# A change to a kernel

A Trainium2 kernel in raw Bass. Each change is traced through the code before it is run; then its result is given, and at the end why.

## The inputs

From the reference program:

~~~python
kernel_name = 'mk_decoder_preln_d2_seqx_r8_2d64e8'
~~~

The reference program's inputs, by name, type and shape:

~~~text
x: float32 [32, 64, 128]
ctx_512: float32 [32, 64, 64]
itok_BxS2xS_0_7: int32 [32, 64, 64]
L0_attn_wq: float32 [128, 128]
L0_attn_bq: float32 [128]
L0_attn_wk: float32 [128, 128]
L0_attn_bk: float32 [128]
L0_attn_wv: float32 [128, 128]
L0_attn_bv: float32 [128]
L0_attn_wo: float32 [128, 128]
L0_attn_bo: float32 [128]
L0_xattn_Wq: float32 [128, 1024]
L0_xattn_Wk: float32 [64, 1024]
L0_xattn_Wv: float32 [64, 1024]
L0_xattn_Wo: float32 [1024, 128]
L0_xattn_bo: float32 [128]
L0_ffn_W1: float32 [128, 32]
L0_ffn_b1: float32 [32]
L0_ffn_W2: float32 [32, 8]
L0_ffn_b2: float32 [8]
L0_ffn_Wa: float32 [8, 128, 512]
L0_ffn_Wb: float32 [8, 512, 128]
L1_attn_Wq: float32 [128, 128]
L1_attn_Wk: float32 [128, 128]
L1_attn_Wv: float32 [128, 128]
L1_attn_Wo: float32 [128, 128]
L1_attn_norm_w: float32 [16]
L1_xattn_proj_in: float32 [8, 256, 128]
L1_xattn_proj_out: float32 [8, 128, 256]
L1_ffn_Wr: float32 [128, 16]
L1_ffn_br: float32 [16]
L1_ffn_W1: float32 [16, 128, 512]
L1_ffn_W3: float32 [16, 128, 512]
L1_ffn_W2: float32 [16, 512, 128]
L1_ffn_gamma: float32 [16, 128]
L1_ffn_beta: float32 [16, 128]
~~~

## The kernel

This version passes the check below. Parts that the changes do not touch are left out, as marked.

~~~python
from contextlib import ExitStack
import numpy as np
import concourse.bass as bass
from concourse import mybir
from concourse.alu_op_type import AluOpType as ALU
ACT = mybir.ActivationFunctionType
AX = mybir.AxisListType
F32 = mybir.dt.float32
I32 = mybir.dt.int32
U32 = mybir.dt.uint32
B, S, D = 32, 64, 128
P = 128
T = B * S // P
EPS = 1e-5
H0, DH0 = 16, 8
HX, DX = 16, 64
CD = 64
JX = HX * CD // P
E0, F0, K0, R0 = 8, 512, 3, 32
H1, D1 = 8, 16
EX, FX = 8, 256
E1, F1, K1 = 16, 512, 2
SLOTS = (K1 * B * S + E1 * (P - 1)) // P + 1
CONST_WIDTHS = [P, P + H0, H1, P, P, E1, SLOTS]
G = 4
class Signal:
    def __init__(self, sem, base, per=1, unit=1, credit=0):
        self.sem, self.base, self.per, self.unit, self.credit = sem, base, per, unit, credit
        self.item, self.k = None, 0
    def did(self, instruction, n):
        self.item, self.k = n, self.k + 1 if n == self.item else 1
        assert self.k <= self.per
        instruction.then_inc(self.sem, self.unit)
        return self.at(n, self.k)
    def at(self, n, k=None):
        if n < -self.credit:
            return None
        return self, n, (self.per if k is None else k)
class Line(Signal):
    def __init__(self, sem, unit=1):
        super().__init__(sem, 0, 1, unit)
        self.count = 0
    def did(self, instruction):
        self.count += 1
        return super().did(instruction, Item(self.count - 1))
    def all(self):
        return self.at(Item(self.count - 1))
class Alternating:
    def __init__(self, even, odd):
        self.pair = even, odd
    def did(self, instruction, n):
        return self.pair[n.c % 2].did(instruction, n.half())
    def at(self, n):
        return self.pair[n.c % 2].at(n.half())
class Signals:
    def __init__(self, nc, ctx):
        self.nc, self.ctx, self.made, self.used = nc, ctx, {}, {}
    def new(self, count, per=1, unit=1, credit=0, queue="own"):
        kept = self.made.setdefault((unit, queue), [])
        k = self.used.setdefault((unit, queue), 0)
        if k == len(kept):
            kept.append([self.ctx.enter_context(self.nc.semaphore(f"{queue}_{unit}_{k}")), 0])
        self.used[(unit, queue)] = k + 1
        if credit:
            self.nc.vector.sem_inc(kept[k][0], credit * per * unit)
        base = kept[k][1] + credit * per * unit
        kept[k][1] = base + count * per * unit
        return Signal(kept[k][0], base, per, unit, credit)
    def alternating(self, count, per=1, queue="own"):
        return Alternating(self.new(-(-count // 2), per, 16, queue=queue), self.new(count // 2, per, 16, queue=queue))
    def recycle(self):
        self.used = {}
class Item:
    def __init__(self, c, i=None, scale=0):
        self.c, self.i, self.scale = c, i, scale
    def __sub__(self, d):
        return Item(self.c - d, self.i, self.scale)
    def __add__(self, d):
        return self - -d
    def upto(self, last):
        return self if self.i is not None else Item(min(self.c, last))
    def half(self):
        return Item(self.c // 2, self.i, self.scale // 2)
    def __lt__(self, other):
        return self.c < other
    def __eq__(self, other):
        return other is not None and self.c == other.c and self.i is other.i
    def times(self, a, b=0):
        return self.c * a + b if self.i is None else self.i * (self.scale * a) + (self.c * a + b)
def after(engine, *marks):
    latest = {}
    for signal, n, k in filter(None, marks):
        reached = n.c * signal.per + k
        if signal not in latest or reached > latest[signal][0]:
            latest[signal] = reached, n
    for signal, (reached, n) in latest.items():
        u = signal.unit
        engine.wait_ge(signal.sem, n.times(signal.per * u, (reached - n.c * signal.per) * u + signal.base))
def pipeline(nc, count, steps, lead=0):
    depth = max(lag for lag, _ in steps)
    def at(m, parity, low=0, high=None):
        for lag, step in steps:
            if high is None or low <= m.c - lag < high:
                step(m - lag, (parity - lag) % 2)
    start = depth + 2
    passes = max(0, count - start) // 2
    for m in range(start):
        at(Item(m), m % 2, 0, count)
    if passes:
        with nc.Fori(0, passes) as i:
            for u in range(2):
                at(Item(start + u, i, 2), (start + u) % 2)
    for m in range(start + 2 * passes, count + depth):
        at(Item(m), m % 2, 0, count)
def build(nc, a, out, stages=6):
    a = dict(a)
    a["routes_w"] = nc.dram_tensor("routes_w", (B, E0), F32, kind="Internal").ap()
    for n in ("routed_rows", "expert_rows"):
        a[n] = nc.dram_tensor(n, (SLOTS * P, D), F32, kind="Internal").ap()
    ctx = ExitStack()
    with ctx:
        def sem(name):
            return ctx.enter_context(nc.semaphore(name))
        def sb(name, shape, dt=F32, at=None):
            return (at or ctx).enter_context(nc.sbuf_tensor(name, shape, dt))
        def twice(name, shape, dt=F32, at=None):
            return [sb(f"{name}{u}", shape, dt, at) for u in range(2)]
        PE, DVE, ACTE, POOL, SP = nc.tensor, nc.vector, nc.scalar, nc.gpsimd, nc.sync
        v = nc.vector
        signals = Signals(nc, ctx)
        new = signals.new
        bank = [ctx.enter_context(nc.psum_tensor(f"bank{k}", [P, 512], F32)) for k in range(8)]
        pe_line, dve_line, act_line, pool_line, sp_line = (Line(sem(f"{n}_line")) for n in ("pe", "dve", "act", "pool", "sp"))
        spare = sem("spare")
        def apart(engine, *marks):
            after(engine, *marks)
            engine.sem_inc(spare)
        def stage_end(keep=False):
            ends = [line.did(engine.drain()) for engine, line in
                    ((PE, pe_line), (DVE, dve_line), (ACTE, act_line), (POOL, pool_line))]
            for engine in (PE, DVE, ACTE, POOL, SP):
                after(engine, *ends)
            if not keep:
                signals.recycle()
        def chain(*instructions):
            for make in instructions:
                done = dve_line.did(make())
                after(DVE, done)
            return done
        def fill(dst, value):
            after(POOL, pool_line.all() if pool_line.count else None)
            return pool_line.did(nc.gpsimd.memset(dst, value))
        def loads(name):
            return Line(sem(name), 16)
        def load(line, dst, src, queue=SP):
            return line.did(queue.dma_start(dst, src))
        def row(src, parts=P):
            return src.rearrange("(o n) -> o n", o=1).to_broadcast([parts, src.shape[0]])
        X = sb("X", [P, T, D])
        HT = sb("HT", [P, T, P])
        consts = sb("consts", [P, a["consts"].shape[1]])
        at = iter(np.cumsum([0] + CONST_WIDTHS).tolist())
        ident, same_head0, head_of1, causal, before, ids, slot_start = (
            consts[:, c:c + w] for c, w in zip(at, CONST_WIDTHS))
        neghalf = sb("neghalf", [P, H1])
        hT = twice("hT", [P, P])
        o_tok, oT = twice("o_tok", [P, D]), twice("oT", [P, P])
        norm_sets = [tuple(twice(f"{name}_{k}_", [P, w]) for name, w in (("h", D), ("stat", 6), ("mv", 2), ("ve", 1), ("rstd", 1)))
                     for k in range(2)]
        pooled = sb("pooled", [P, B])
# ... lines 171 to 181 left out
        r_ld, a_ld, t_ld = loads("router_loaded"), loads("causal_weights_loaded"), loads("router1_loaded")
        first_ld, zones_ld, ens_ld = loads("first_loaded"), loads("zone_weights_loaded"), loads("ensemble_weights_loaded")
        experts_ld, narrow_ld = loads("expert_weights_loaded"), loads("expert_second_weights_loaded")
        out_st = loads("stored")
        x_view = a["x"].rearrange("b s d -> (b s) d").rearrange("(t p) d -> p t d", p=P)
        load(first_ld, X[:], x_view)
        load(first_ld, consts[:], a["consts"])
        neghalf_set = fill(neghalf[:], -0.5)
        class Norm:
            def __init__(self, turn_bank, keep=None, pool_step=None, count=T, buffers=0, sharing=None, credit=0):
                self.turn, self.keep, self.pool_step, self.sharing = turn_bank, keep, pool_step, sharing or (lambda n: None)
                self.h, self.stat, self.mv, self.ve, self.rstd = norm_sets[buffers]
                self.stats, self.root, self.normed = new(count, 3, credit=credit), new(count, credit=credit), new(count, credit=credit)
                self.turned, self.moved = new(count, credit=credit), new(count, credit=credit)
                self.added = new(count, credit=credit) if pool_step else None
            def measure(self, n, u, *ready):
                after(DVE, *ready, self.normed.at(n - 2), self.stats.at(n - 2))
                self.stats.did(v.bn_stats(self.stat[u][:], X[:, n.times(1), :]), n)
            def gather(self, n, u):
                apart(DVE, self.stats.at(n, 1), self.normed.at(n - 2))
                self.stats.did(v.bn_aggr(self.mv[u][:], self.stat[u][:]), n)
            def invert(self, n, u):
                after(DVE, self.stats.at(n, 2), self.root.at(n - 2))
                done = self.stats.did(v.tensor_scalar(self.ve[u][:], self.mv[u][:, 1:2], EPS, None, ALU.add), n)
                after(POOL, done, self.normed.at(n - 2))
                self.root.did(nc.gpsimd.tensor_tensor(self.rstd[u][:], self.ve[u][:], neghalf[:, 0:1], ALU.pow), n)
            def begin(self, n, u, *ready):
                self.measure(n, u, *ready)
                self.gather(n, u)
                self.invert(n, u)
            def finish(self, n, u, *read):
                after(DVE, self.root.at(n), self.stats.at(n), self.turned.at(n - 2), self.added.at(n - 2) if self.added else None)
                x, h = X[:, n.times(1), :], self.h[u]
                normed = self.normed.did(v.tensor_scalar(h[:], x, self.mv[u][:, 0:1], self.rstd[u][:, 0:1],
                                                         ALU.subtract, ALU.mult), n)
                if self.added:
                    after(POOL, normed)
                    self.added.did(self.pool_step(n, u, x, h[:]), n)
                after(PE, normed, self.moved.at(n - 1), self.sharing(n))
                turned = self.turned.did(nc.tensor.transpose(self.turn, h[:], ident), n)
                after(ACTE, turned, *read)
                dst = hT[u][:] if self.keep is None else self.keep[:, n.times(1), :]
                self.moved.did(nc.scalar.activation(dst, self.turn, ACT.Copy), n)
        w1 = ExitStack()
        wq0, wkv0, wo0 = sb("wq0", [P, D], at=w1), sb("wkv0", [P, 2 * D], at=w1), sb("wo0", [P, D], at=w1)
        bq0, bkv0, bo0 = sb("bq0", [P, 1], at=w1), sb("bkv0", [1, 2 * D], at=w1), sb("bo0", [P, D], at=w1)
        load(first_ld, wq0[:], a["L0_attn_wq"])
        load(first_ld, wkv0[:, 0:D], a["L0_attn_wk"])
        load(first_ld, wkv0[:, D:2 * D], a["L0_attn_wv"])
        load(first_ld, wo0[:], a["L0_attn_wo"], ACTE)
        load(first_ld, bq0[:], a["L0_attn_bq"].rearrange("(n o) -> n o", o=1), ACTE)
        load(first_ld, bkv0[:, 0:D], row(a["L0_attn_bk"], 1), ACTE)
        load(first_ld, bkv0[:, D:2 * D], row(a["L0_attn_bv"], 1), ACTE)
        load(first_ld, bo0[:], row(a["L0_attn_bo"]), ACTE)
        wqk = sb("wqk", [P, JX, P], at=w1)
        wvo = sb("wvo", [P, JX, D], at=w1)
        box = sb("box", [P, D], at=w1)
        ones_row = sb("ones_row", [1, P], at=w1)
        q_exps, q_pos, qf, k_exps, k_pos, kf = (twice(n, [P, P], at=w1) for n in ("q_exps", "q_pos", "qf", "k_exps", "k_pos", "kf"))
        vones, kvsum = (twice(n, [P, 2, D + H0], at=w1) for n in ("vones", "kvsum"))
        den = twice("den", [P, H0], at=w1)
        w1a = ExitStack()
        wqT = sb("wqT", [P, JX, P], at=w1a)
        wkT = sb("wkT", [P, JX, P], at=w1a)
        wvT = sb("wvT", [P, JX, P], at=w1a)
        wox = sb("wox", [P, JX, D], at=w1a)
        cx_ld = loads("cross_weights_loaded")
        fill(wkT[:], 0.0)
        zeroed = fill(wvT[:], 0.0)
        load(cx_ld, wqT[:], a["L0_xattn_WqT"].rearrange("(j p) n -> p j n", p=P))
        load(cx_ld, wox[:], a["L0_xattn_Wo"].rearrange("(j p) n -> p j n", p=P))
        load(cx_ld, box[:], row(a["L0_xattn_bo"]))
        after(SP, zeroed)
        for w, name in ((wkT, "L0_xattn_WkT"), (wvT, "L0_xattn_WvT")):
            src = a[name].rearrange("(j g p) n -> g p j n", g=2, p=DX)
            for g in range(2):
                load(cx_ld, w[g * DX:(g + 1) * DX, :, g * CD:(g + 1) * CD], src[g])
        load(r_ld, rw1[:], a["L0_ffn_W1"])
        load(r_ld, rw2[:], a["L0_ffn_W2"])
        load(r_ld, rb1[:], a["L0_ffn_b1"].rearrange("(n o) -> n o", o=1))
        load(r_ld, rb2[:], row(a["L0_ffn_b2"], B))
        load(a_ld, wqk1[:, 0, :], a["L1_attn_WqT"])
        load(a_ld, wqk1[:, 1, :], a["L1_attn_WkT"])
        load(a_ld, wv1[:], a["L1_attn_WvT"])
        load(a_ld, wo1[:], a["L1_attn_WoT"])
        for k in range(H1):
            load(a_ld, nw1[k * D1:(k + 1) * D1, :], a["L1_attn_norm_w"].rearrange("(n o) -> n o", o=1))
        load(t_ld, wr[:], a["L1_ffn_Wr"])
        load(t_ld, br[:], row(a["L1_ffn_br"]))
        load(zones_ld, wza, a["L0_ffn_Wa"].rearrange("e d f -> d e f"))
        load(zones_ld, wzb.rearrange("p e c d -> p (e c) d"), a["L0_ffn_Wb"].rearrange("e (c p) d -> p (e c) d", p=P))
        load(ens_ld, wpi[:], a["proj_inT"])
        load(ens_ld, wpo[:].rearrange("p e c i -> p (e c) i"), a["proj_outT"].rearrange("e (c p) i -> p (e c) i", p=P))
        load(experts_ld, w13[:, :, 0:F1], a["L1_ffn_W1"].rearrange("e d f -> d e f"))
        load(experts_ld, w13[:, :, F1:], a["L1_ffn_W3"].rearrange("e d f -> d e f"))
        fill(ones_row[:], 1.0)
        for u in range(2):
            fill(vones[u][:], 0.0)
            fill(vones[u][0:S, 0, D:], 1.0)
            fill(vones[u][S:P, 1, D:], 1.0)
        for engine in (PE, DVE, ACTE, POOL):
            after(engine, pool_line.all(), first_ld.all())
        norm = Norm(bank[0][:, 0:P], pool_step=lambda n, u, x, h: nc.gpsimd.tensor_tensor(x, x, bo0[:], ALU.add))
        made, q_read, kv_read, q_mapped, k_mapped = new(T, 2), new(T, 2), new(T, 4), new(T), new(T)
        sums_made, sums_masked, applied, divided = new(T), new(T), new(T), new(T, 3)
        o_turned, o_moved, projected, streamed = new(T), new(T), new(T), new(T)
        def attn_project(n, u):
            after(PE, norm.moved.at(n), q_read.at(n - 1), kv_read.at(n - 1))
            q = made.did(nc.tensor.matmul(bank[1][:, 0:P], wq0[:], hT[u][:], start=True, stop=True), n)
            nc.tensor.matmul(bank[2][:, 0:2 * D], ones_row[:], bkv0[:], start=True, stop=False)
            kv = made.did(nc.tensor.matmul(bank[2][:, 0:2 * D], hT[u][:], wkv0[:], start=False, stop=True), n)
            after(ACTE, q, q_mapped.at(n - 2))
            q_read.did(nc.scalar.activation(q_exps[u][:], bank[1][:, 0:P], ACT.Exp, bias=bq0[:, 0:1]), n)
            q_read.did(nc.scalar.activation(q_pos[u][:], bank[1][:, 0:P], ACT.Relu, bias=bq0[:, 0:1]), n)
            after(ACTE, kv, k_mapped.at(n - 2))
            kv_read.did(nc.scalar.activation(k_exps[u][:], bank[2][:, 0:D], ACT.Exp), n)
            kv_read.did(nc.scalar.activation(k_pos[u][:], bank[2][:, 0:D], ACT.Relu), n)
            after(ACTE, sums_made.at(n - 2))
            for half, slot in ((slice(0, S), 0), (slice(S, P), 1)):
                kv_read.did(nc.scalar.activation(vones[u][half, slot, 0:D], bank[2][half, D:2 * D], ACT.Copy), n)
        def attn_map(n, u):
            for mapped, read, exps, pos, dst, before_ in ((q_mapped, q_read.at(n), q_exps, q_pos, qf, applied.at(n - 2)),
                                                          (k_mapped, kv_read.at(n, 2), k_exps, k_pos, kf, sums_made.at(n - 2))):
                after(DVE, read, before_)
                mapped.did(v.scalar_tensor_tensor(out=dst[u][:], in0=exps[u][:], scalar=1.0, in1=pos[u][:],
                                                  op0=ALU.min, op1=ALU.add), n)
        def attn_sums(n, u):
            after(PE, k_mapped.at(n), kv_read.at(n), sums_masked.at(n - 1))
            sums_made.did(nc.tensor.matmul(bank[3][:, 0:2 * (D + H0)], kf[u][:], vones[u][:].rearrange("p a d -> p (a d)"),
                                           start=True, stop=True), n)
        def attn_mask(n, u):
            after(DVE, sums_made.at(n), applied.at(n - 2))
            sums_masked.did(v.tensor_tensor(
                kvsum[u][:], bank[3][:, 0:2 * (D + H0)].rearrange("p (a d) -> p a d", a=2),
                same_head0.unsqueeze(1).to_broadcast([P, 2, D + H0]), ALU.mult), n)
        def attn_apply(n, u):
            after(PE, sums_masked.at(n), q_mapped.at(n), divided.at(n - 1))
            for b in range(2):
                m = nc.tensor.matmul(bank[4][b * S:b * S + S, 0:D + H0], qf[u][:, b * S:b * S + S], kvsum[u][:, b, :],
                                     start=True, stop=True)
            applied.did(m, n)
        def attn_guard(n, u):
            after(DVE, applied.at(n), divided.at(n - 2), o_turned.at(n - 2))
            divided.did(v.tensor_scalar(den[u][:], bank[4][:, D:D + H0], 1e-6, None, ALU.add), n)
        def attn_invert(n, u):
            after(DVE, divided.at(n, 1))
            divided.did(v.reciprocal(den[u][:], den[u][:]), n)
        def attn_divide(n, u):
            after(DVE, divided.at(n, 2))
            divided.did(v.tensor_tensor(
                o_tok[u][:].rearrange("p (h e) -> p h e", h=H0), bank[4][:, 0:D].rearrange("p (h e) -> p h e", h=H0),
                den[u][:].unsqueeze(2).to_broadcast([P, H0, DH0]), ALU.mult), n)
        def attn_turn(n, u):
            after(PE, divided.at(n), o_moved.at(n - 1))
            m = o_turned.did(nc.tensor.transpose(bank[5][:, 0:P], o_tok[u][:], ident), n)
            after(ACTE, m, projected.at(n - 2))
            o_moved.did(nc.scalar.activation(oT[u][:], bank[5][:, 0:P], ACT.Copy), n)
        def attn_out(n, u):
            after(PE, o_moved.at(n), streamed.at(n - 1))
            projected.did(nc.tensor.matmul(bank[6][:, 0:P], oT[u][:], wo0[:], start=True, stop=True), n)
        def attn_stream(n, u):
            after(DVE, projected.at(n), norm.added.at(n))
            x = X[:, n.times(1), :]
            streamed.did(v.tensor_tensor(x, x, bank[6][:, 0:P], ALU.add), n)
        nc.scalar.preload_act_table(ACT.Exp)
        pipeline(nc, T, [(1, lambda n, u: norm.finish(n, u, made.at(n - 2))), (2, attn_project), (4, attn_apply), (3, attn_sums),
                         (0, norm.measure), (6, attn_out), (5, attn_turn), (4, attn_guard), (0, norm.gather), (4, attn_invert),
                         (0, norm.invert), (4, attn_divide), (6, attn_stream), (3, attn_mask), (2, attn_map)])
        stage_end()
        after(PE, cx_ld.all())
        for j in range(JX):
            quarter = slice((j % 4) * P, (j % 4 + 1) * P)
            nc.tensor.matmul(bank[j // 4][:, quarter], wqT[:, j, :], wkT[:, j, :], start=True, stop=True)
            m = nc.tensor.matmul(bank[2 + j // 4][:, quarter], wvT[:, j, :], wox[:, j, :], start=True, stop=True)
        m = pe_line.did(m)
        after(DVE, m)
        after(ACTE, m)
        for k in range(2):
            fours = slice(4 * k, 4 * k + 4)
            dve_line.did(v.tensor_copy(wqk[:, fours, :], bank[k][:].rearrange("p (j n) -> p j n", j=4)))
            act_line.did(nc.scalar.activation(wvo[:, fours, :], bank[2 + k][:].rearrange("p (j n) -> p j n", j=4), ACT.Copy))
        stage_end()
        w1a.close()
        if stages >= 2:
            w2 = ExitStack()
            qx = twice("qx", [P, JX, P], at=w2)
            pr = twice("pr", [P, HX, S], at=w2)
            prT = twice("prT", [P, JX, P], at=w2)
            ov = twice("ov", [P, JX, P], at=w2)
            ctxT = twice("ctxT", [P, 2, P], at=w2)
            ctxd = twice("ctxd", [P, 2, P], at=w2)
            top, tot = twice("top", [P, HX], at=w2), twice("tot", [P, HX], at=w2)
            for u in range(2):
                fill(ctxT[u][:], 0.0)
                fill(ctxd[u][:], 0.0)
            after(SP, pool_line.all())
            keys_in, vals_in = signals.alternating(T, 2, "keys"), signals.alternating(T, 2, "keys")
            norm = Norm(bank[6][:, 0:P], pool_step=lambda n, u, x, h: nc.gpsimd.tensor_tensor(x, x, box[:], ALU.add),
                        sharing=lambda n: zone_norm.moved.at(n - ZONE_LAG))
            zone_norm = Norm(bank[6][:, P:2 * P], keep=HT, buffers=1, sharing=lambda n: norm.moved.at((n + (ZONE_LAG - 1)).upto(T - 1)),
                             pool_step=lambda n, u, x, h: nc.gpsimd.tensor_tensor(x, x, h, ALU.add))
            ZONE_LAG = 5
            summed_tokens = new(T)
            queried, q_moved = new(T, 2), new(T, 2)
            scored, shifted, raised = new(T, 2), new(T, 4), new(T, 2)
            summed, shared = new(T, 4), new(T, 2)
            p_turned, p_moved, mixed, mix_moved = new(T, 2), new(T, 2), new(T, 2), new(T, 2)
            projected, streamed = new(T), new(T)
            def keys_load(n, u):
                after(SP, scored.at(n - 2))
                for g in range(2):
                    d = slice(g * S, (g + 1) * S)
                    keys_in.did(SP.dma_start(ctxT[u][d, :, d], a["ctxT"][bass.ds(n.times(2), 2)].rearrange("b c m -> c b m")), n)
            def values_load(n, u):
                after(SP, mixed.at(n - 2))
                for g in range(2):
                    d = slice(g * S, (g + 1) * S)
                    vals_in.did(SP.dma_start(ctxd[u][d, :, d], a["ctx_512"][bass.ds(n.times(2), 2)].rearrange("b m c -> m b c")), n)
            def cross_query(n, u):
                after(PE, norm.moved.at(n), q_moved.at(n - 1))
                for k in range(2):
                    for j in range(4):
                        m = nc.tensor.matmul(bank[k][:, j * P:(j + 1) * P], wqk[:, 4 * k + j, :], hT[u][:], start=True, stop=True)
                    m = queried.did(m, n)
                    after(ACTE, m, scored.at(n - 2))
                    q_moved.did(nc.scalar.activation(qx[u][:, 4 * k:4 * k + 4, :], bank[k][:].rearrange("p (j n) -> p j n", j=4), ACT.Copy), n)
            def cross_score(n, u):
                after(PE, q_moved.at(n), keys_in.at(n), shifted.at(n - 1))
                for k in range(2):
                    for j in range(4):
                        for b in range(2):
                            m = nc.tensor.matmul(bank[2 + k][b * S:(b + 1) * S, j * P:(j + 1) * P],
                                                 qx[u][:, 4 * k + j, b * S:(b + 1) * S], ctxT[u][:, b, :], start=True, stop=True)
                    heads = slice(8 * k, 8 * k + 8)
                    s = bank[2 + k][:].rearrange("p (h m) -> p h m", h=8)
                    after(DVE, scored.did(m, n), p_turned.at(n - 2))
                    after(DVE, shifted.did(v.tensor_reduce(top[u][:, heads], s, AX.X, ALU.max), n))
                    m = shifted.did(v.tensor_tensor(pr[u][:, heads, :], s, top[u][:, heads].unsqueeze(2).to_broadcast([P, 8, S]),
                                                    ALU.subtract), n)
                    after(ACTE, m)
                    raised.did(nc.scalar.activation(pr[u][:, heads, :], pr[u][:, heads, :], ACT.Exp, scale=DX ** -0.5), n)
            def cross_share(n, u):
                for k in range(2):
                    heads = slice(8 * k, 8 * k + 8)
                    after(DVE, raised.at(n, k + 1), shared.at(n - 2))
                    after(DVE, summed.did(v.tensor_reduce(tot[u][:, heads], pr[u][:, heads, :], AX.X, ALU.add), n))
                    m = summed.did(v.reciprocal(tot[u][:, heads], tot[u][:, heads]), n)
                    after(POOL, m)
                    shared.did(nc.gpsimd.tensor_tensor(pr[u][:, heads, :], pr[u][:, heads, :],
                                                       tot[u][:, heads].unsqueeze(2).to_broadcast([P, 8, S]), ALU.mult), n)
            def cross_turn(n, u):
                for k in range(2):
                    after(PE, shared.at(n, k + 1), mix_moved.at(n - 1))
                    for j in range(4 * k, 4 * k + 4):
                        m = nc.tensor.transpose(bank[4 + k][:, (j % 4) * P:(j % 4 + 1) * P],
                                                pr[u][:, 2 * j:2 * j + 2, :].rearrange("p h m -> p (h m)"), ident)
                    after(ACTE, p_turned.did(m, n), mixed.at(n - 2))
                    p_moved.did(nc.scalar.activation(prT[u][:, 4 * k:4 * k + 4, :],
                                                     bank[4 + k][:].rearrange("p (j n) -> p j n", j=4), ACT.Copy), n)
            def cross_mix(n, u):
                after(PE, p_moved.at(n), vals_in.at(n))
                for b in range(2):
                    m = mixed.did(nc.tensor.matmul(bank[4 + b][:], ctxd[u][:, b, :], prT[u][:, :, b * S:(b + 1) * S],
                                                   start=True, stop=True), n)
                    after(ACTE, m, projected.at(n - 2))
                    mix_moved.did(nc.scalar.activation(ov[u][:, :, b * S:(b + 1) * S],
                                                       bank[4 + b][:].rearrange("p (j n) -> p j n", j=JX), ACT.Copy), n)
            def cross_out(n, u):
                after(PE, mix_moved.at(n), streamed.at(n - 1))
                for j in range(JX):
                    m = nc.tensor.matmul(bank[7][:, 0:D], ov[u][:, j, :], wvo[:, j, :], start=(j == 0), stop=(j == JX - 1))
                after(DVE, projected.did(m, n), norm.added.at(n))
                x = X[:, n.times(1), :]
                streamed.did(v.tensor_tensor(x, x, bank[7][:, 0:D], ALU.add), n)
            def zone_sum(n, u):
                after(DVE, zone_norm.moved.at(n))
                summed_tokens.did(v.tensor_reduce(pooled[:, bass.ds(n.times(2), 2)],
                                                  HT[:, n.times(1), :].rearrange("p (b n) -> p b n", b=2), AX.X, ALU.add), n)
            pipeline(nc, T, [(0, keys_load), (2, values_load), (3, cross_turn),
                             (1, lambda n, u: norm.finish(n, u, queried.at(n - 2))), (ZONE_LAG, zone_norm.finish),
                             (0, norm.measure), (4, lambda n, u: zone_norm.measure(n, u, streamed.at(n))),
                             (0, norm.gather), (4, zone_norm.gather), (0, norm.invert), (4, zone_norm.invert),
                             (2, cross_score), (2, cross_share), (3, cross_mix), (1, cross_query), (ZONE_LAG, zone_sum),
                             (3, cross_out)])
            stage_end()
            w2.close()
        w1.close()
        def experts(count, chunks, w_up, w_down, hid, gate, gelu, beside=None):
            ups, outs = bank[0:4], bank[4:6]
# ... lines 471 to 476 left out
            def widen(g, e, n):
                tokens = HT[:, bass.ds(g * G, G), :]
                for c in range(chunks):
                    up = ups[(e * chunks + c) % len(ups)]
                    act_reads = bool(gelu) or c % 2 == 0
                    after(PE, (by_act if act_reads else by_dve).at(n - back, c + 1 if gelu else None))
                    m = widened.did(nc.tensor.matmul(up[:], w_up[:, e, c * P:(c + 1) * P], tokens, start=True, stop=True), n)
                    dst = hid[e % 2][:, c, :]
                    if act_reads:
                        after(ACTE, m)
                        by_act.did(nc.scalar.activation(dst, up[:], gelu or ACT.Relu), n)
                    else:
                        after(DVE, m)
                        by_dve.did(v.tensor_scalar(dst, up[:], 0.0, None, ALU.max), n)
            def narrow(g, e, n):
                after(PE, by_act.at(n), None if gelu else by_dve.at(n), streamed.at(n - 2))
                o = outs[e % 2]
                for j in range(G):
                    for c in range(chunks):
                        m = nc.tensor.matmul(o[:, j * P:(j + 1) * P], hid[e % 2][:, c, j * P:(j + 1) * P], w_down[:, e, c, :],
                                             start=(c == 0), stop=(c == chunks - 1))
                after(DVE, narrowed.did(m, n), streamed.at(n - 1))
                for j in range(G):
                    x = X[:, g * G + j, :]
                    streamed.did(v.scalar_tensor_tensor(out=x, in0=o[:, j * P:(j + 1) * P], scalar=gate[:, g * G + j, e:e + 1],
                                                        in1=x, op0=ALU.mult, op1=ALU.add), n)
            with nc.Fori(0, T // G) as g:
                for e in range(count + 1):
# ... lines 505 to 518 left out
        if stages >= 3:
# ... lines 520 to 525 left out
            zone_w = sb("zone_w", [P, T, E0], at=w3)
            ghid = twice("ghid", [P, F0 // P, G * P], at=w3)
            after(PE, r_ld.all())
            m = pe_line.did(nc.tensor.matmul(bank[6][0:R0, 0:B], rw1[:], pooled[:], start=True, stop=True))
            after(ACTE, m, r_ld.all())
            m = act_line.did(nc.scalar.activation(rh[:], bank[6][0:R0, 0:B], ACT.Tanh, bias=rb1[:, 0:1], scale=1.0 / S))
            after(PE, m)
            m = pe_line.did(nc.tensor.matmul(bank[7][0:B, 0:E0], rh[:], rw2[:], start=True, stop=True))
            after(DVE, m, r_ld.all())
            m = chain(lambda: v.tensor_tensor(prob[:], bank[7][0:B, 0:E0], rb2[:], ALU.add),
                      lambda: v.tensor_reduce(one[:], prob[:], AX.X, ALU.max),
                      lambda: v.tensor_scalar(prob[:], prob[:], one[:, 0:1], None, ALU.subtract))
            after(ACTE, m)
            after(DVE, act_line.did(nc.scalar.activation(prob[:], prob[:], ACT.Exp)))
            nc.scalar.preload_act_table(ACT.Gelu_apprx_tanh)
            chain(lambda: v.tensor_reduce(one[:], prob[:], AX.X, ALU.add),
                  lambda: v.reciprocal(one[:], one[:]),
                  lambda: v.tensor_scalar(prob[:], prob[:], one[:, 0:1], None, ALU.mult),
                  lambda: v.max(best[:], prob[:]),
                  lambda: v.max_index(best_at[:], best[:], prob[:]),
                  lambda: v.tensor_copy(best_atf[:], best_at[:]),
                  lambda: v.tensor_reduce(one[:], best[:, 0:K0], AX.X, ALU.add),
                  lambda: v.reciprocal(one[:], one[:]),
                  lambda: v.tensor_scalar(best[:], best[:], one[:, 0:1], None, ALU.mult))
            for k in range(K0):
                dst = zone_b if k == 0 else picked0
                m = chain(lambda: v.tensor_scalar(dst[:], ids[0:B, 0:E0], best_atf[:, k:k + 1], best[:, k:k + 1],
                                                  ALU.is_equal, ALU.mult))
                if k > 0:
                    m = chain(lambda: v.tensor_tensor(zone_b[:], zone_b[:], picked0[:], ALU.add))
# ... lines 556 to 558 left out
            for g in range(2):
                load(routes_ld, zone_w[g * S:(g + 1) * S, :, :],
                     a["routes_w"].rearrange("(o t g) k -> g o t k", o=1, g=2)[g].to_broadcast([S, T, E0]))
        if stages >= 3:
            after(DVE, g_ld.all())
# ... lines 564 to 567 left out
            def make_gate(g, e, n):
                tiles = bass.ds(g * G, G)
                after(DVE, gates.at(n - 1))
                after(DVE, gates.did(v.scalar_tensor_tensor(out=picked[:], in0=chosen[:, tiles, :], scalar=float(e),
                                                            in1=weight[:, tiles, :], op0=ALU.is_equal, op1=ALU.mult), n))
                gates.did(v.tensor_reduce(gate[:, tiles, e:e + 1], picked[:], AX.X, ALU.add), n)
            experts(E0, F0 // P, wza, wzb, ghid, zone_w, ACT.Gelu_apprx_tanh, make_gate)
            stage_end()
            load(narrow_ld, w2e, a["L1_ffn_W2"].rearrange("e (c p) d -> p (e c) d", p=P))
        if stages >= 4:
            w4 = ExitStack()
            kT, qT = twice("kT", [P, P], at=w4), twice("qT", [P, P], at=w4)
            qh = twice("qh", [P, H1, P], at=w4)
            sm = twice("sm", [P, H1, P], at=w4)
            v1, o17 = twice("v1_", [P, H1, D1 + 1], at=w4), twice("o17_", [P, H1, D1 + 1], at=w4)
            dn, sq, on = twice("dn", [P, H1], at=w4), twice("sq", [P, H1, D1], at=w4), twice("on", [P, H1, D1], at=w4)
            for u in range(2):
                fill(v1[u][:], 1.0)
            after(DVE, a_ld.all())
            m = chain(lambda: v.tensor_scalar(wo1[:], wo1[:], nw1[:, 0:1], None, ALU.mult))
            for engine in (PE, ACTE, DVE):
                after(engine, a_ld.all(), pool_line.all(), m)
            W17 = H1 * (D1 + 1)
            PER_BANK = 3
            norm = Norm(bank[0][:, 0:P], sharing=lambda n: ens_norm.moved.at(n - ENS_LAG))
            ens_norm = Norm(bank[0][:, P:2 * P], keep=HT, buffers=1, sharing=lambda n: norm.moved.at((n + (ENS_LAG - 1)).upto(T - 1)))
            ENS_LAG = 5
            qkv_made, qkv_moved, spread = new(T), new(T, 3), new(T)
            scored, masked = new(T, 2), new(T, 2)
            mixed, taken = new(T), new(T, H1)
            divided, rooted, normed = new(T, 6), new(T), new(T)
            o_turned, o_moved, projected, streamed = new(T), new(T), new(T), new(T)
            def causal_project(n, u):
                after(PE, norm.moved.at(n), qkv_moved.at(n - 1))
                nc.tensor.matmul(bank[1][:, 0:P], wqk1[:, 0, :], hT[u][:], start=True, stop=True)
                nc.tensor.matmul(bank[1][:, P:2 * P], wqk1[:, 1, :], hT[u][:], start=True, stop=True)
                m = qkv_made.did(nc.tensor.matmul(bank[1][:, 2 * P:3 * P], hT[u][:], wv1[:], start=True, stop=True), n)
                after(ACTE, m, spread.at(n - 2), scored.at(n - 2), mixed.at(n - 2))
                q = qkv_moved.did(nc.scalar.activation(qT[u][:], bank[1][:, 0:P], ACT.Copy), n)
                qkv_moved.did(nc.scalar.activation(kT[u][:], bank[1][:, P:2 * P], ACT.Copy), n)
                qkv_moved.did(nc.scalar.activation(v1[u][:, :, 0:D1], bank[1][:, 2 * P:3 * P].rearrange("p (h d) -> p h d", h=H1),
                                                   ACT.Copy), n)
                after(POOL, q, scored.at(n - 2))
                spread.did(nc.gpsimd.tensor_tensor(qh[u][:], qT[u][:].unsqueeze(1).to_broadcast([P, H1, P]),
                                                   head_of1.unsqueeze(2).to_broadcast([P, H1, P]), ALU.mult), n)
            def causal_score(n, u):
                after(PE, spread.at(n), qkv_moved.at(n), masked.at(n - 1))
                for k in range(2):
                    m = scored.did(nc.tensor.matmul(bank[2 + k][:], kT[u][:], qh[u][:, 4 * k:4 * k + 4, :].rearrange("p h n -> p (h n)"),
                                                    start=True, stop=True), n)
                    after(DVE, m, mixed.at(n - 2))
                    masked.did(v.tensor_tensor(sm[u][:, 4 * k:4 * k + 4, :], bank[2 + k][:].rearrange("p (h n) -> p h n", h=4),
                                               causal.unsqueeze(1).to_broadcast([P, 4, P]), ALU.mult), n)
            def causal_mix(n, u):
                after(PE, masked.at(n), taken.at(n - 1))
                places = [(bank[4 + hd // PER_BANK], hd % PER_BANK) for hd in range(H1)]
                for hd, (bk, r) in enumerate(places):
                    m = nc.tensor.matmul(bk[:, r * W17:(r + 1) * W17], sm[u][:, hd, :], v1[u][:].rearrange("p h d -> p (h d)"),
                                         start=True, stop=True)
                after(DVE, mixed.did(m, n), divided.at(n - 2))
                for hd, (bk, r) in enumerate(places):
                    c = r * W17 + hd * (D1 + 1)
                    taken.did(v.tensor_copy(o17[u][:, hd, :], bk[:, c:c + D1 + 1]), n)
            def causal_divide(n, u):
                row_sum = o17[u][:, :, D1]
                wide_dn = dn[u][:].unsqueeze(2).to_broadcast([P, H1, D1])
                after(DVE, taken.at(n), normed.at(n - 2), o_turned.at(n - 2))
                for make in (
                    lambda: v.scalar_tensor_tensor(out=dn[u][:], in0=row_sum, scalar=-1.0, in1=row_sum, op0=ALU.mult, op1=ALU.max),
                    lambda: v.tensor_scalar(dn[u][:], dn[u][:], 1.0, None, ALU.max),
                    lambda: v.reciprocal(dn[u][:], dn[u][:]),
                    lambda: v.tensor_tensor(on[u][:], o17[u][:, :, 0:D1], wide_dn, ALU.mult),
                    lambda: v.tensor_tensor(sq[u][:], on[u][:], on[u][:], ALU.mult),
                    lambda: v.tensor_reduce(dn[u][:], sq[u][:], AX.X, ALU.add)):
                    m = divided.did(make(), n)
                    after(DVE, m)
            def causal_root(n, u):
                after(DVE, divided.at(n))
                m = rooted_in.did(v.tensor_scalar(dn[u][:], dn[u][:], 1.0 / D1, EPS, ALU.mult, ALU.add), n)
                after(POOL, m)
                rooted.did(nc.gpsimd.tensor_tensor(dn[u][:], dn[u][:], neghalf[:, 0:H1], ALU.pow), n)
            rooted_in = new(T)
            def causal_turn(n, u):
                after(DVE, rooted.at(n))
                m = normed.did(v.tensor_tensor(on[u][:], on[u][:], dn[u][:].unsqueeze(2).to_broadcast([P, H1, D1]), ALU.mult), n)
                after(PE, m, streamed.at(n - 1))
                m = o_turned.did(nc.tensor.transpose(bank[7][:, 0:P], on[u][:].rearrange("p h d -> p (h d)"), ident), n)
                after(ACTE, m, projected.at(n - 2))
                o_moved.did(nc.scalar.activation(oT[u][:], bank[7][:, 0:P], ACT.Copy), n)
            def causal_out(n, u):
                after(PE, o_moved.at(n))
                m = projected.did(nc.tensor.matmul(bank[7][:, P:2 * P], oT[u][:], wo1[:], start=True, stop=True), n)
                after(DVE, m)
                x = X[:, n.times(1), :]
                streamed.did(v.tensor_tensor(x, x, bank[7][:, P:2 * P], ALU.add), n)
# ... lines 663 to 694 left out
            def score(n, u):
                after(PE, norm.moved.at(n), kept.at(n - 1))
                m = scored.did(nc.tensor.matmul(bank[6][:, 0:E1], hT[u][:], wr[:], start=True, stop=True), n)
                after(ACTE, m)
                kept.did(nc.scalar.activation(lg[:, n.times(1), :], bank[6][:, 0:E1], ACT.Copy), n)
# ... lines 700 to 780 left out
            def dispatch(n, u):
                for engine in (DVE, ACTE):
                    after(engine, sent_rows.at(n))
                m1_ = placed.did(v.tensor_copy(row_at[u][:], where[:, n.times(1), :]), n)
                m2_ = copied.did(nc.scalar.activation(sent_row[u][:], Hn[:, n.times(1), :], ACT.Copy), n)
                apart(POOL, m1_, m2_)
                for k in range(K1):
                    sent_rows.did(nc.gpsimd.indirect_dma_start(
                        a["routed_rows"], bass.IndirectOffsetOnAxis(ap=row_at[u][:, k:k + 1], axis=0), sent_row[u][:], None), n + 2)
# ... lines 790 to 804 left out
            def expert_of(engine, n):
                return engine.value_load(slot_e[0:1, bass.ds(n.times(1), 1)], min_val=0, max_val=E1 - 1)
            def slot_load(n, u):
                after(SP, x_turned.at(n - 2))
                rows_in.did(SP.dma_start(xg[u][:], a["routed_rows"][bass.ds(n.times(P), P), :]), n)
            def slot_affine(n, u):
                e = expert_of(SP, n)
                after(SP, scaled.at(n - 2))
                affine_in.did(SP.dma_start(gb[u][:], a["gamma_beta"][bass.ds(e, 1), :].to_broadcast([P, 2 * D])), n)
            def slot_turn(n, u):
                after(PE, rows_in.at(n), x_moved.at(n - 1))
                m = x_turned.did(nc.tensor.transpose(bank[7][:, 0:P], xg[u][:], ident), n)
                after(ACTE, m, widened.at(n - 2))
                x_moved.did(nc.scalar.activation(hT[u][:], bank[7][:, 0:P], ACT.Copy), n)
            def slot_widen(n, u):
                e = expert_of(PE, n)
                after(PE, x_moved.at(n), gated.at(n - 2), product.at(n - 2))
                up1, up3 = bank[2 * u], bank[2 * u + 1]
                m1_ = widened.did(nc.tensor.matmul(up1[:], hT[u][:], w13[:, e, 0:F1], start=True, stop=True), n)
                m3_ = widened.did(nc.tensor.matmul(up3[:], hT[u][:], w13[:, e, F1:2 * F1], start=True, stop=True), n)
                after(ACTE, m1_, p_turned.at(n - 2))
                m = gated.did(nc.scalar.activation(silu[u][:], up1[:], ACT.Silu), n)
                after(DVE, m, m3_)
                product.did(v.tensor_tensor(silu[u][:], silu[u][:], up3[:], ALU.mult), n)
            def slot_turn_hidden(n, u):
                after(PE, product.at(n), p_moved.at(n - 1))
                for c in range(F1 // P):
                    m = nc.tensor.transpose(bank[4][:, c * P:(c + 1) * P], silu[u][:, c * P:(c + 1) * P], ident)
                after(ACTE, p_turned.did(m, n), narrowed.at(n - 2))
                p_moved.did(nc.scalar.activation(prodT[u][:], bank[4][:].rearrange("p (c n) -> p c n", c=F1 // P), ACT.Copy), n)
# ... lines 835 to 846 left out
            def slot_finish(n, u):
                after(DVE, rooted.at(n), y_out.at(n - 2))
                m = normed.did(v.tensor_scalar(yn[u][:], bank[5 + u][:, 0:D], mv[u][:, 0:1], rstd[u][:, 0:1],
                                               ALU.subtract, ALU.mult), n)
                after(POOL, m, affine_in.at(n))
                after(POOL, scaled.did(nc.gpsimd.tensor_tensor(yn[u][:], yn[u][:], gb[u][:, 0:D], ALU.mult), n))
                scaled.did(nc.gpsimd.tensor_tensor(yn[u][:], yn[u][:], gb[u][:, D:2 * D], ALU.add), n)
            def slot_store(n, u):
                after(SP, scaled.at(n))
                y_out.did(SP.dma_start(a["expert_rows"][bass.ds(n.times(P), P), :], yn[u][:]), n)
# ... lines 857 to 867 left out
            def fetch(n, u):
                after(DVE, got_rows.at(n - 2))
                m = placed.did(v.tensor_copy(row_at[u][:], where[:, n.times(1), :]), n)
                apart(POOL, m, taken.at(n - 2))
                for k in range(K1):
                    got_rows.did(nc.gpsimd.indirect_dma_start(
                        got[k][u][:], None, a["expert_rows"], bass.IndirectOffsetOnAxis(ap=row_at[u][:, k:k + 1], axis=0)), n)
            def combine(n, u):
                after(DVE, got_rows.at(n))
                x = X[:, n.times(1), :]
                for k, w in enumerate((m1, m2)):
                    m = taken.did(v.scalar_tensor_tensor(out=x, in0=got[k][u][:], scalar=w[:, bass.ds(n.times(1), 1)],
                                                         in1=x, op0=ALU.mult, op1=ALU.add), n)
                    after(DVE, m)
                after(SP, m)
                stored.did(SP.dma_start(o_view[bass.ds(n.times(P), P), :], x), n)
# ... lines 884 to 895 left out
def constants():
    r, c = np.arange(P)[:, None], np.arange(P)[None, :]
    masks = [r == c, np.concatenate([r // DH0 == c // DH0, r // DH0 == c[:, :H0]], axis=1), r // D1 == c[:, :H1],
             (r // S == c // S) & (c >= r), r < c,
             c[:, :E1] + 0 * r, P * c[:, :SLOTS] + 0 * r]
    return np.concatenate([m.astype(np.float32) for m in masks], axis=1)
# ... lines 902 to 915 left out
def kernel(**inputs):
    import concourse.bacc as bacc
    from concourse.bass_utils import run_bass_kernel_spmd
    arrays = lay_out(inputs)
    nc = bacc.Bacc("TRN2", target_bir_lowering=False, num_devices=1)
    args = {n: nc.dram_tensor(f"in_{n}", v.shape, mybir.dt.from_np(v.dtype), kind="ExternalInput").ap()
            for n, v in arrays.items()}
    build(nc, args, nc.dram_tensor("out_x", (B, S, D), F32, kind="ExternalOutput").ap())
    r = run_bass_kernel_spmd(nc, [{f"in_{n}": v for n, v in arrays.items()}], core_ids=[0])
    return r.results[0]["out_x"]
~~~

## The check

Each version is built for the chip and then run in the instruction-level simulator with its race detector on. The run must end, and the outputs must be finite and agree with the reference within bounds. A version can fail by a data race, a semaphore race, a deadlock, NaN or inf, wrong values, a read of memory that it has not written, or a refusal by the build. The simulator fills memory that was never written with NaN and refuses most reads of bytes that still belong to an earlier tile. The race detector takes semaphore waits and drains, with what follows from them, as order. Queue order serves between TensorE's matmuls and transposes, except in the row-tile case below; on another engine it does not order a compute instruction's write after an earlier compute instruction's read, whatever the distance. It also counts as data races, when nothing orders them, two engines on one PSUM bank and 32-partition quadrant, reads included; two matmuls from different row tiles of one tiling mode into one bank and quadrant; and two Pool instructions in which different Q7 cores both read or both write the same 16 partitions, the cores being counted from each operand's start partition. A wait on an engine's compute instruction covers its earlier compute instructions. Most reads of SBUF or PSUM bytes last written under another tensor's name are refused, padding included.

## Change 1, to the kernel above

~~~diff
--- before.py
+++ after.py
@@ -224,21 +224,21 @@
                 self.moved.did(nc.scalar.activation(dst, self.turn, ACT.Copy), n)
         w1 = ExitStack()
         wq0, wkv0, wo0 = sb("wq0", [P, D], at=w1), sb("wkv0", [P, 2 * D], at=w1), sb("wo0", [P, D], at=w1)
-        bq0, bkv0, bo0 = sb("bq0", [P, 1], at=w1), sb("bkv0", [1, 2 * D], at=w1), sb("bo0", [P, D], at=w1)
+        bq0, bkv0, bo0 = sb("bq0", [P, 1], at=w1), sb("bkv0", [P, 2 * D], at=w1), sb("bo0", [P, D], at=w1)
         load(first_ld, wq0[:], a["L0_attn_wq"])
         load(first_ld, wkv0[:, 0:D], a["L0_attn_wk"])
         load(first_ld, wkv0[:, D:2 * D], a["L0_attn_wv"])
         load(first_ld, wo0[:], a["L0_attn_wo"], ACTE)
         load(first_ld, bq0[:], a["L0_attn_bq"].rearrange("(n o) -> n o", o=1), ACTE)
-        load(first_ld, bkv0[:, 0:D], row(a["L0_attn_bk"], 1), ACTE)
-        load(first_ld, bkv0[:, D:2 * D], row(a["L0_attn_bv"], 1), ACTE)
+        load(first_ld, bkv0[:, 0:D], row(a["L0_attn_bk"]), ACTE)
+        load(first_ld, bkv0[:, D:2 * D], row(a["L0_attn_bv"]), ACTE)
         load(first_ld, bo0[:], row(a["L0_attn_bo"]), ACTE)
         wqk = sb("wqk", [P, JX, P], at=w1)
         wvo = sb("wvo", [P, JX, D], at=w1)
         box = sb("box", [P, D], at=w1)
-        ones_row = sb("ones_row", [1, P], at=w1)
         q_exps, q_pos, qf, k_exps, k_pos, kf = (twice(n, [P, P], at=w1) for n in ("q_exps", "q_pos", "qf", "k_exps", "k_pos", "kf"))
-        vones, kvsum = (twice(n, [P, 2, D + H0], at=w1) for n in ("vones", "kvsum"))
+        kvb = twice("kvb", [P, 2 * D + H0], at=w1)
+        kvsum = twice("kvsum", [P, 2, D + H0], at=w1)
         den = twice("den", [P, H0], at=w1)
         w1a = ExitStack()
         wqT = sb("wqT", [P, JX, P], at=w1a)
@@ -274,41 +274,39 @@
         load(ens_ld, wpo[:].rearrange("p e c i -> p (e c) i"), a["proj_outT"].rearrange("e (c p) i -> p (e c) i", p=P))
         load(experts_ld, w13[:, :, 0:F1], a["L1_ffn_W1"].rearrange("e d f -> d e f"))
         load(experts_ld, w13[:, :, F1:], a["L1_ffn_W3"].rearrange("e d f -> d e f"))
-        fill(ones_row[:], 1.0)
         for u in range(2):
-            fill(vones[u][:], 0.0)
-            fill(vones[u][0:S, 0, D:], 1.0)
-            fill(vones[u][S:P, 1, D:], 1.0)
+            fill(kvb[u][:, 2 * D:], 1.0)
         for engine in (PE, DVE, ACTE, POOL):
             after(engine, pool_line.all(), first_ld.all())
         norm = Norm(bank[0][:, 0:P], pool_step=lambda n, u, x, h: nc.gpsimd.tensor_tensor(x, x, bo0[:], ALU.add))
-        made, q_read, kv_read, q_mapped, k_mapped = new(T, 2), new(T, 2), new(T, 4), new(T), new(T)
+        made, q_read, biased, k_read, q_mapped, k_mapped = new(T, 2), new(T, 2), new(T), new(T, 2), new(T), new(T)
         sums_made, sums_masked, applied, divided = new(T), new(T), new(T), new(T, 3)
         o_turned, o_moved, projected, streamed = new(T), new(T), new(T), new(T)
         def attn_project(n, u):
-            after(PE, norm.moved.at(n), q_read.at(n - 1), kv_read.at(n - 1))
-            q = made.did(nc.tensor.matmul(bank[1][:, 0:P], wq0[:], hT[u][:], start=True, stop=True), n)
-            nc.tensor.matmul(bank[2][:, 0:2 * D], ones_row[:], bkv0[:], start=True, stop=False)
-            kv = made.did(nc.tensor.matmul(bank[2][:, 0:2 * D], hT[u][:], wkv0[:], start=False, stop=True), n)
-            after(ACTE, q, q_mapped.at(n - 2))
+            after(PE, norm.moved.at(n), q_read.at(n - 1), biased.at(n - 1))
+            made.did(nc.tensor.matmul(bank[1][:, 0:P], wq0[:], hT[u][:], start=True, stop=True), n)
+            made.did(nc.tensor.matmul(bank[2][:, 0:2 * D], hT[u][:], wkv0[:], start=True, stop=True), n)
+        def attn_exps(n, u):
+            after(ACTE, made.at(n, 1), q_mapped.at(n - 2))
             q_read.did(nc.scalar.activation(q_exps[u][:], bank[1][:, 0:P], ACT.Exp, bias=bq0[:, 0:1]), n)
             q_read.did(nc.scalar.activation(q_pos[u][:], bank[1][:, 0:P], ACT.Relu, bias=bq0[:, 0:1]), n)
-            after(ACTE, kv, k_mapped.at(n - 2))
-            kv_read.did(nc.scalar.activation(k_exps[u][:], bank[2][:, 0:D], ACT.Exp), n)
-            kv_read.did(nc.scalar.activation(k_pos[u][:], bank[2][:, 0:D], ACT.Relu), n)
-            after(ACTE, sums_made.at(n - 2))
-            for half, slot in ((slice(0, S), 0), (slice(S, P), 1)):
-                kv_read.did(nc.scalar.activation(vones[u][half, slot, 0:D], bank[2][half, D:2 * D], ACT.Copy), n)
+            after(DVE, made.at(n), k_read.at(n - 2), sums_made.at(n - 2))
+            m = biased.did(v.tensor_tensor(kvb[u][:, 0:2 * D], bank[2][:, 0:2 * D], bkv0[:], ALU.add), n)
+            after(ACTE, m, k_mapped.at(n - 2))
+            k_read.did(nc.scalar.activation(k_exps[u][:], kvb[u][:, 0:D], ACT.Exp), n)
+            k_read.did(nc.scalar.activation(k_pos[u][:], kvb[u][:, 0:D], ACT.Relu), n)
         def attn_map(n, u):
             for mapped, read, exps, pos, dst, before_ in ((q_mapped, q_read.at(n), q_exps, q_pos, qf, applied.at(n - 2)),
-                                                          (k_mapped, kv_read.at(n, 2), k_exps, k_pos, kf, sums_made.at(n - 2))):
+                                                          (k_mapped, k_read.at(n), k_exps, k_pos, kf, sums_made.at(n - 2))):
                 after(DVE, read, before_)
                 mapped.did(v.scalar_tensor_tensor(out=dst[u][:], in0=exps[u][:], scalar=1.0, in1=pos[u][:],
                                                   op0=ALU.min, op1=ALU.add), n)
         def attn_sums(n, u):
-            after(PE, k_mapped.at(n), kv_read.at(n), sums_masked.at(n - 1))
-            sums_made.did(nc.tensor.matmul(bank[3][:, 0:2 * (D + H0)], kf[u][:], vones[u][:].rearrange("p a d -> p (a d)"),
-                                           start=True, stop=True), n)
+            after(PE, k_mapped.at(n), biased.at(n), sums_masked.at(n - 1))
+            for b in range(2):
+                rows = slice(b * S, b * S + S)
+                m = nc.tensor.matmul(bank[3][:, b * (D + H0):(b + 1) * (D + H0)], kf[u][rows, :], kvb[u][rows, D:], start=True, stop=True)
+            sums_made.did(m, n)
         def attn_mask(n, u):
             after(DVE, sums_made.at(n), applied.at(n - 2))
             sums_masked.did(v.tensor_tensor(
@@ -344,9 +342,10 @@
             x = X[:, n.times(1), :]
             streamed.did(v.tensor_tensor(x, x, bank[6][:, 0:P], ALU.add), n)
         nc.scalar.preload_act_table(ACT.Exp)
-        pipeline(nc, T, [(1, lambda n, u: norm.finish(n, u, made.at(n - 2))), (2, attn_project), (4, attn_apply), (3, attn_sums),
-                         (0, norm.measure), (6, attn_out), (5, attn_turn), (4, attn_guard), (0, norm.gather), (4, attn_invert),
-                         (0, norm.invert), (4, attn_divide), (6, attn_stream), (3, attn_mask), (2, attn_map)])
+        pipeline(nc, T, [(1, lambda n, u: norm.finish(n, u, made.at(n - 2))), (4, attn_apply), (0, norm.measure), (3, attn_sums),
+                         (0, norm.gather), (6, attn_out), (5, attn_turn), (2, attn_project),
+                         (4, attn_guard), (0, norm.invert), (4, attn_invert), (3, attn_mask), (4, attn_divide), (6, attn_stream),
+                         (2, attn_exps), (2, attn_map)])
         stage_end()
         after(PE, cx_ld.all())
         for j in range(JX):
~~~

### Trace

1. Hunks in order.
 - Allocations: `bkv0` goes from `[1, 2 * D]` to `[P, 2 * D]`, and its two ACT-queue loads broadcast over 128 partitions.
 - `ones_row` and `vones` go. `kvb` (twice, `[P, 272]`) comes, and `kvsum` keeps its shape.
 - Fills: only `kvb[u][:, 2 * D:]`, 16 columns of 1.0.
 - Signals: `kv_read` (per 4) goes. `biased` (per 1) and `k_read` (per 2) come.
 - `attn_project` keeps only PE work: bank 1 and bank 2, with no bias matmul.
 - New `attn_exps`: ACT reads bank 1, DVE adds the bias from bank 2 into `kvb`, ACT reads `kvb`.
 - `attn_map` waits on `k_read.at(n)`.
 - `attn_sums`: one 128-row matmul into bank 3 becomes two 64-row matmuls into bank 3.
 - `pipeline` list: reordered, with `attn_exps` added at lag 2.

2. Loads and fills. Are all bytes of `bkv0` and `kvb` written before being read? `row(a["L0_attn_bk"])` with the default `parts=P` fills columns 0:128 on all partitions, and the `bv` load fills 128:256. Both increment `first_ld`, and `after(engine, pool_line.all(), first_ld.all())` holds DVE for them. In `kvb`, columns 256:272 come from the Pool fills, which the same line waits for on PE. Columns 0:256 come from the DVE add, and PE waits `biased.at(n)`. Every column has a writer under its own name. The memset is 4-byte SBUF, legal on Pool. Closed.

3. Space. `bkv0` keeps its per-partition bytes, since an allocation is reserved on all partitions. `ones_row` frees 512 bytes, `vones` frees 2 × 1152 and `kvb` takes 2 × 1088. The total shrinks.

4. `attn_project` at n = 0, 1, 2. It waits `norm.moved.at(n), q_read.at(n - 1), biased.at(n - 1)`. At n = 0 the last two are None. At n = 1, bank 1 is rewritten after both ACT reads of item 0, and bank 2 after the DVE add of item 0. Nothing else reads bank 2 in this stage, because the K and V reads now go to `kvb`. `made.did` runs twice per item, so per = 2 fits, and `made.at(n, 1)` is the query matmul. `hT[u]` is overwritten by `norm.finish` only after `made.at(n - 2)`, both matmuls. Closed.

5. `attn_exps`. Could `kvb[u]` be overwritten while in use? The add waits `k_read.at(n - 2), sums_made.at(n - 2)`: the first covers ACT's reads of columns 0:128, the second PE's reads of columns 128:272. The ACT writes of `k_exps[u]` and `k_pos[u]` wait `k_mapped.at(n - 2)`, the DVE reader. The ACT writes of `q_exps[u]` and `q_pos[u]` wait `q_mapped.at(n - 2)`. The add has one PSUM input (bank 2) and one SBUF input, within the one-PSUM-tensor limit the Trainium skill gives on its PSUM page. ACT reads `kvb` after `m`. Closed.

6. `attn_map`. `q_read.at(n)` means both query activations, and `k_read.at(n)` both key activations. The writes of `kf[u]` wait `sums_made.at(n - 2)` and those of `qf[u]` wait `applied.at(n - 2)`. Closed.

7. Does the new order deadlock? Take pass m = 10. PE's order is: transpose of item 9, apply 6, sums 7, out 4, turn 5, project 8. Apply 6 needs `sums_masked` 6, issued in pass 9. Sums 7 needs `k_mapped` 7 and `biased` 7 (pass 9) and `sums_masked` 6. Out 4 needs `o_moved` 4 (pass 9). Turn 5 needs `divided` 5 (pass 9). Project 8 needs `moved` 8 (pass 9) and `biased` 7.
 DVE's order: finish 9, measure 10, gather 10, guard 6, the epsilon add in `invert` 10, invert 6, mask 7, divide 6, stream 4, bias add 8, map 8. Guard needs apply 6, mask needs sums 7, the bias add needs project 8, all already issued on PE without waiting for later DVE work. The map needs ACT's four activations of item 8, whose waits are `made` 8 and `biased` 8. No cycle appears; with 16 items the first and last passes only drop steps.

8. `attn_sums` values. Old: `vones` was block-structured, so batch 0's rows fed columns 0:144 and batch 1's rows columns 144:288. New: for b = 0, `kf[u][0:64, :]` against `kvb[u][0:64, 128:272]` into `bank[3][:, 0:144]`; for b = 1, rows 64:128 into `bank[3][:, 144:288]`. Each is a sum over 64 tokens, with V in 128 columns and ones in 16. Layout and values match what `attn_mask` reads. The second `start=True` clears bits in the bank but not data, and nothing accumulates afterwards, so values survive the flags.

9. Is the pair in `attn_sums` ordered against itself? The operands of the first matmul start at partition 0 with 64 rows; those of the second start at partition 64 with 64 rows. The Trainium skill's TensorE page takes the row tile from where `lhsT` and `rhs` start in SBUF, so these are row tiles 0 and 64 of one tiling mode, each with 128 output columns. Both outputs use partitions 0..127 of bank 3, so all four quadrants are shared; disjoint columns do not help, since the PSUM page states that two TensorE writes from different row tiles of one tiling mode into one bank × quadrant at the same time raise a collision. The loop body is only
 `m = nc.tensor.matmul(bank[3][:, b * (D + H0):(b + 1) * (D + H0)], kf[u][rows, :], kvb[u][rows, D:], start=True, stop=True)`
 with no increment on the first and no `after(PE, ...)` between them. `sums_made.did(m, n)` follows only the second. Queue order does not serve across row tiles of one tiling mode in one bank and quadrant under the check. The fault occurs at n = 0, in pass 3, and for each item.

10. Is the similar shape in `attn_apply` a counterexample? There `qf[u][:, ...]` uses all 128 rows, and the outputs are partitions 0:64 and 64:128, so these are column tiles in different quadrants. `cross_score` is the same. Neither puts two row tiles into one quadrant, so neither excuses step 9.

11. The rest of bank 3. `attn_sums` waits `sums_masked.at(n - 1)` before rewriting, and `attn_mask` waits `sums_made.at(n)`, whose increment sits on the later matmul. The DVE side is ordered with the PE stream.

12. Weighing. Data, space, waits and pipeline order close. One fault stands and does not depend on the schedule: the two 64-row matmuls of `attn_sums` write all quadrants of bank 3 from row tiles 0 and 64 with nothing between them. The forecast is that the race detector reports a PSUM conflict in the first attention stage, at the first item.

Verdict before the run: it fails with a data race (chance of passing: 4 in 100).

### Result

The version failed with a data race.

~~~text
PsumBankConflict: PSUM bank conflict (core 0): PE WRITE(bank3) and the earlier PE WRITE(bank3) both use PSUM bank 3, partitions 0-31, and nothing orders them: the earlier instruction is PE instruction #6 and engine PE is only synchronized with PE instructions through #4. PSUM collision: two Tensor Engine matmuls from different row tiles (stationary operands at SBUF partitions 0 and 64, tiling mode 64x128) write the same PSUM bank quadrant (partitions 0-127 and 0-127) without ordering. The PE array runs different row tiles of one tiling mode concurrently; on trn2 this is NRT error 1004 (PSUM_COLLISION) at 4 or more fp32 columns per matmul and silently wrong sums at 1-2 columns.
Prior Instruction I-190 :  PE Matmult wait:S[own_1_8]>=1 out=[dt.float32@bank3_set:[[512, 128], [1, 144]]] in=[dt.float32@kvb0_set+128:[[272, 64], [1, 144]], dt.float32@kf0_set:[[128, 64], [1, 128]]] start_tensor_calc=True stop_tensor_calc=True tile_size=(64, 128) tile_position=(0, 0) 
Current Instruction I-191 :  PE Matmult out=[dt.float32@bank3_set+144:[[512, 128], [1, 144]]] in=[dt.float32@kvb0_set+17536:[[272, 64], [1, 144]], dt.float32@kf0_set+8192:[[128, 64], [1, 128]]] start_tensor_calc=True stop_tensor_calc=True tile_size=(64, 128) tile_position=(64, 0)  update:S[own_1_12]++1
~~~

## Trying a fix

Step 9 found this fault. I-190 and I-191 are the two matmuls of `attn_sums`, from row tiles 0 and 64 (mode 64x128), both into bank 3, partitions 0-127. The second needs the first's completion: PE is synchronized only through #4, while the first is #6.

~~~diff
--- before.py
+++ after.py
@@ -281,5 +281,5 @@
         norm = Norm(bank[0][:, 0:P], pool_step=lambda n, u, x, h: nc.gpsimd.tensor_tensor(x, x, bo0[:], ALU.add))
         made, q_read, biased, k_read, q_mapped, k_mapped = new(T, 2), new(T, 2), new(T), new(T, 2), new(T), new(T)
-        sums_made, sums_masked, applied, divided = new(T), new(T), new(T), new(T, 3)
+        sums_made, sums_masked, applied, divided = new(T, 2), new(T), new(T), new(T, 3)
         o_turned, o_moved, projected, streamed = new(T), new(T), new(T), new(T)
         def attn_project(n, u):
@@ -306,6 +306,7 @@
             for b in range(2):
                 rows = slice(b * S, b * S + S)
+                after(PE, sums_made.at(n, 1) if b else None)
                 m = nc.tensor.matmul(bank[3][:, b * (D + H0):(b + 1) * (D + H0)], kf[u][rows, :], kvb[u][rows, D:], start=True, stop=True)
-            sums_made.did(m, n)
+                sums_made.did(m, n)
         def attn_mask(n, u):
             after(DVE, sums_made.at(n), applied.at(n - 2))
~~~

Each matmul now increments `sums_made`, and the second waits for the first. The next item's first matmul follows `sums_masked.at(n - 1)`, which follows both. With `new(T, 2)`, every `sums_made.at(n)` and `sums_made.at(n - 2)` counts both halves. PE waits only on its own earlier instruction, so no cycle arises. No tensor grows. The remaining risk is a second fault in the reordered stage that this one hid; steps 4 to 7 hold on recounting. Chance of passing: 88 in 100.

The patched version passed the check.

The run confirms that the patch cures the fault under the check; the patched version was not run on a chip. The batch split and the single `attn_mask` read stay. The patch gives up the overlap of the two 64-row matmuls, which sharing bank 3 requires. "steps 4 to 7 hold on recounting" is too wide: step 7 leaves out the waits `q_mapped.at(n - 2)` and `k_mapped.at(n - 2)`, though its conclusion holds.

## Why change 1 failed

The deciding rule is on the Trainium skill's PSUM page: different row tiles may not write one bank and quadrant at the same time. By the check, queue order does not serve between them.

Before the change, a single matmul over the block-structured `vones` left no second row tile.

A chip would be harmed too (not run): at 144 columns the PSUM page and the message give error 1004.

The trace in hindsight. Step 9 decided it; its "128 output columns" are the array columns of each row tile, while each output has 144 columns in PSUM. Recounting step 3 gives 512, 2 × 1152 and 2 × 1088 bytes, as written. Step 7 has one false phrase: the four activations' "waits are `made` 8 and `biased` 8", whereas the code also waits `q_mapped.at(n - 2)` and `k_mapped.at(n - 2)`, item 6 here; both are earlier DVE work, so its conclusion holds. Step 10's distinction of column tiles from row tiles agrees with the code. The patched version's run shows no fault in the waits and pipeline order that steps 4 to 7 closed.

To carry over. When a change splits a matmul's contraction rows into two partition ranges, check whether both outputs land in the same PSUM bank and quadrant: different columns and TensorE queue order do not separate row tiles of one tiling mode, so each needs its own bank or quadrant, or a real wait or an explicit drain between them.
